# A change to a kernel

A Trainium2 kernel in Tile. Each change is traced through the code before it is run; then its result is given, and at the end why.

## The inputs

From the reference program:

~~~python
kernel_name = 'mk_seq_postln_d4_jaxref_r8_78e143'
~~~

The reference program's inputs, by name, type and shape:

~~~text
L0_attn_x: float32 [1, 1024, 256]
L0_attn_Wq: float32 [256, 2048]
L0_attn_Wk: float32 [256, 512]
L0_attn_Wv: float32 [256, 512]
L0_attn_Wo: float32 [2048, 256]
L0_attn_lam: float32 [16]
L0_ffn_Wr: float32 [256, 8]
L0_ffn_Wg: float32 [8, 256, 256]
L0_ffn_Wu: float32 [8, 256, 256]
L0_ffn_Wd: float32 [8, 256, 256]
L1_attn_Wq: float32 [256, 2048]
L1_attn_bq: float32 [2048]
L1_attn_Wk: float32 [256, 2048]
L1_attn_bk: float32 [2048]
L1_attn_Wv: float32 [256, 2048]
L1_attn_bv: float32 [2048]
L1_attn_Wo: float32 [2048, 256]
L1_attn_bo: float32 [256]
L1_ffn_w_gate_up: float32 [2048, 256]
L1_ffn_w_proj: float32 [256, 1024]
L2_attn_W_qkv: float32 [768, 256]
L2_attn_W_proj: float32 [256, 256]
L2_ffn_gate_W_packed: int32 [2048, 128]
L2_ffn_gate_scales: float32 [2048, 8]
L2_ffn_up_W_packed: int32 [2048, 128]
L2_ffn_up_scales: float32 [2048, 8]
L2_ffn_down_W_packed: int32 [256, 1024]
L2_ffn_down_scales: float32 [256, 64]
L3_attn_Wq: float32 [2048, 256]
L3_attn_Wk: float32 [512, 256]
L3_attn_Wv: float32 [512, 256]
L3_attn_Wo: float32 [256, 2048]
L3_attn_q_scale: float32 [128]
L3_attn_k_scale: float32 [128]
L3_ffn_router_w: float32 [64, 256]
L3_ffn_gate_up_proj: float32 [64, 128, 256]
L3_ffn_down_proj: float32 [64, 256, 64]
L3_ffn_shared_gate_w: float32 [64, 256]
L3_ffn_shared_up_w: float32 [64, 256]
L3_ffn_shared_down_w: float32 [256, 64]
L3_ffn_shared_expert_gate_w: float32 [1, 256]
~~~

## The kernel

This version passes the check below. Parts that the changes do not touch are left out, as marked.

~~~python
import math
from contextlib import ExitStack, contextmanager
import ml_dtypes
import numpy as np
import concourse.bass as bass
# ... lines 6 to 11 stand in the diff
BF16 = mybir.dt.bfloat16
I32 = mybir.dt.int32
U32 = mybir.dt.uint32
AF = mybir.ActivationFunctionType
ALU = mybir.AluOpType
AX = mybir.AxisListType
P = 128
T = 1024
NT = T // P
D = 256
NC = D // P
HALF = 512
# ... lines 24 to 29 stand in the diff
        self.count = 0
        sizes = {
            "const": 1, "state": 1, "w": 10, "st": 16,
        }
        self.pools = {
            n: ctx.enter_context(tc.tile_pool(name=n, bufs=b)) for n, b in sizes.items()
        }
        self.later = []
        self.pools["dram"] = ctx.enter_context(
            tc.tile_pool(name="dram", bufs=1, space=bass.MemoryType.DRAM)
# ... lines 40 to 42 left out
    def scope(self, wide=2, **sizes):
        with ExitStack() as ctx:
            for n, b in sizes.items():
                self.pools[n] = ctx.enter_context(
                    self.tc.tile_pool(name=f"{n}_{self.count}", bufs=b, reuse_waits="tile")
# ... lines 48 to 58 left out
    def tile(self, pool, shape, dtype=F32, tag=None, bufs=None):
        self.count += 1
        tag = tag or pool
        return self.pools[pool].tile(
            list(shape), dtype, tag=tag, name=f"{tag}_{self.count}", bufs=bufs
        )
    def wide(self):
        return self.tile("wide", [P, 2 * HALF])
    def bank(self):
        return self.tile("bank", [P, HALF])
    def weights(self, shape, source):
        t = self.tile("w", shape)
        self.nc.sync.dma_start(out=t, in_=source)
        return t
    def reload(self, stored, dtype=F32):
# ... lines 74 to 76 left out
    def constants(self):
        nc = self.nc
        def const(tag, shape, dtype=F32):
            return self.tile("const", shape, dtype, tag)
        self.ident = const("ident", [P, P])
# ... lines 82 to 89 left out
        self.ones = const("ones", [P, 1])
# ... lines 91 to 95 left out
        iota = const("iota_i", [P, 8], I32)
        nc.gpsimd.iota(iota, pattern=[[1, 8]], base=0, channel_multiplier=0)
# ... lines 98 to 100 left out
        nc.gpsimd.memset(self.minus_half, -0.5)
        self.eps = {}
        for e in (LN_EPS, float(np.finfo(np.float32).eps), 1e-6, 128e-6):
            self.eps[e] = const(f"eps{len(self.eps)}", [P, 1])
            nc.gpsimd.memset(self.eps[e], e)
# ... lines 106 to 111 stand in the diff
    def in_order(self, transfers=False):
        e = mybir.EngineType
        engines = {e.PE, e.Activation, e.DVE, e.Pool}
        return self.tc.manual_schedule(engines=engines | {e.SP} if transfers else engines)
    def xcols(self, c, lo, n):
        return self.xT[:, c, PAD + lo : PAD + lo + n]
    def project(self, out, weight, lo, n):
        for c in range(NC):
            self.nc.tensor.matmul(
                out, lhsT=weight(c), rhs=self.xcols(c, lo, n), start=c == 0, stop=c == NC - 1
            )
    def project_rows(self, out, weight, lo, n=P):
# ... lines 124 to 127 left out
    def transpose_two(self, t, split=False, parts=None):
        ps = self.bank()
        for c in range(NC):
            for i in range(2):
                at = (c * 2 + i) * P
# ... lines 133 to 136 left out
        ps = ps.rearrange("p (c n) -> p c n", c=NC)
# ... lines 138 to 145 left out
        for half in range(2):
            self.norm_half(half)
    def norm_half(self, half):
        tiles = range(4 * half, 4 * half + 4)
        stats = self.tile("st", [P, 4, 2])
        for t in tiles:
            self.add_stats(t, stats)
        rstd = self.rsqrt(stats[:, :, 1], 4, LN_EPS)
        for t in tiles:
            self.norm_tile(t, stats, rstd[:, t % 4 : t % 4 + 1])
    def add_stats(self, t, stats):
        six = self.tile("st", [P, 6])
        self.nc.vector.bn_stats(six, self.x[:, t, :])
        self.nc.vector.bn_aggr(stats[:, t % 4, :], six)
    def norm_tile(self, t, stats, rstd):
        self.nc.vector.tensor_scalar(
            self.x[:, t, :], self.x[:, t, :], stats[:, t % 4, 0:1], rstd, ALU.subtract, ALU.mult
        )
    def power(self, v, n, eps, scale=1.0, tag=None):
        r = self.tile("st", [P, n], tag=tag, bufs=tag and 4)
        self.nc.vector.tensor_scalar(r, v, scale, eps, ALU.mult, ALU.add)
        self.nc.gpsimd.tensor_tensor(r, r, self.minus_half.to_broadcast([P, n]), ALU.pow)
        return r
    def rsqrt(self, v, n, eps, scale=1.0, tag=None):
        r = self.tile("st", [P, n], tag=tag, bufs=tag and 4)
# ... lines 171 to 173 left out
    def gather(self, out, source, index):
        self.nc.gpsimd.indirect_dma_start(
            out=out, out_offset=None, in_=source,
            in_offset=bass.IndirectOffsetOnAxis(ap=index, axis=0),
        )
    def add_rows(self, t, y):
        self.nc.vector.tensor_tensor(self.x[:, t, :], y, self.x[:, t, :], ALU.add)
    def exp_scores(self, scores, n, scale=None, masked=False):
# ... lines 182 to 186 left out
        st = self.tile("st", [P, 3])
        top, total, low = (st[:, i : i + 1] for i in range(3))
# ... lines 189 to 192 left out
        probs = self.tile("p4", [P, 2 * HALF])
# ... lines 194 to 203 left out
        for lo in range(0, n, HALF):
# ... lines 205 to 215 left out
    LAG = 3
    def ffn(self, chunks, count, hidden, before=iter(()), lag=LAG):
        nc = self.nc
        acc = [self.wide() for _ in range(NC)]
        held = {}
        def add_up(i, half):
            size, gate, up, down, more = held[i] if half == 0 else held.pop(i)
            g, u = self.bank()[:size], self.bank()[:size]
            self.project(g, gate, half * HALF, HALF)
            next(before, None)
            self.project(u, up, half * HALF, HALF)
            next(before, None)
            h = hidden(g, u, half, more)
            for m in range(NC):
                nc.tensor.matmul(
                    acc[m][:, half * HALF : (half + 1) * HALF],
                    lhsT=down[:, m * P : (m + 1) * P], rhs=h, start=i == 0, stop=i == count - 1,
                )
        for i in range(count + lag):
            if i < count:
                held[i] = next(chunks)
                add_up(i, 0)
            if i == lag - 1:
                for _ in before:
                    pass
            if i >= lag:
                add_up(i - lag, 1)
            if i == count - 1:
                self.add_ffn(acc, 0)
        self.add_ffn(acc, 1)
    def add_ffn(self, acc, half, scale=None):
        nc = self.nc
        yT = [self.tile("p4", [P, HALF]) for _ in range(NC)]
# ... lines 249 to 272 left out
        lo = 32 * self.blocks[0] if slot else 0
        return slice(lo, lo + 32 * self.blocks[slot])
    def turn(self, probs, slot):
        k, n = self.k, self.blocks[slot] * P
        if slot == 0:
            self.turned = k.tile("turned", [P, k.turned])[:, : 4 * self.width]
        squares = self.turned.rearrange("p (b r) -> p b r", b=4)[:, :, self.columns(slot)]
        k.nc.vector.transpose(
            squares.rearrange("p b (k q) -> p b k q", q=32),
            probs[:, :n].rearrange("p (k i b) -> p b k i", b=4, i=32),
        )
        if slot == 1:
            for a in range(4):
                k.nc.sync.dma_start(
                    out=self.pt[:, a, : self.width],
                    in_=self.turned[a * 32 : a * 32 + 32, :].rearrange("i (b r) -> i b r", b=4),
                )
# ... lines 290 to 292 left out
        for lo in range(0, blocks, 4):
# ... lines 294 to 305 left out
        lo = 32 * self.blocks[0] if first else 0
# ... lines 307 to 317 left out
class Pipe:
    LAG = 5
    def __init__(self, k, base, slope, more):
        self.k, self.base, self.slope, self.more = k, base, slope, more
# ... lines 322 to 324 left out
        self.first, self.rest, self.queued, self.left = None, [], [], 0.0
    def then(self, steps):
        self.queued.append([self.LAG, steps])
    def unit(self, query, key, blocks, pair, slot, scale=None, masked=False):
        k = self.k
        before = self.norm()
        sc = k.scores(query, key, blocks * P, masked)
        probs, inv = k.exp_scores(sc, blocks * P, scale, masked)
# ... lines 333 to 338 left out
        before, self.first = self.first, None
# ... lines 340 to 343 left out
    def turn(self, before):
        if before:
            probs, _, _, pair, slot = before
            if pair.on_pe:
                self.turning.append(pair.turn_on_pe(probs, slot))
            else:
                pair.turn(probs, slot)
        for waiting in self.soon, self.queued:
            for q in waiting:
                q[0] -= 1
            while waiting and waiting[0][0] <= 0:
                self.rest.append(waiting.pop(0)[1])
# ... lines 356 to 390 left out
        rows = slice(h * 64, h * 64 + 64)
# ... lines 392 to 404 left out
    k.same = k.tile("mask", [P, P], BF16, tag="same")
    for h in (0, 64):
        rows = slice(h, h + 64)
# ... lines 408 to 414 left out
    table = k.tile("rope", [P, 2, T])
    wq, wo = [None] * 4, [None] * 4
    def load(g):
        cols = slice(g * 512, (g + 1) * 512)
        wq[g] = k.weights(
            [P, NC, 512], a["L0_attn_Wq"][:, cols].rearrange("(c p) f -> p c f", p=P)
        )
        wo[g] = k.weights(
            [P, 4, D], a["L0_attn_Wo"][cols, :].rearrange("(h p) m -> p h m", p=P)
        )
# ... lines 425 to 430 left out
    for pair in range(2):
# ... lines 432 to 439 left out
        parts = []
# ... lines 441 to 454 left out
        for rows, out in first:
            nc.gpsimd.tensor_tensor(out, x[rows, 0], y[rows, 1], ALU.subtract)
        for rows, out in second:
            nc.gpsimd.tensor_tensor(out, y[rows, 0], x[rows, 1], ALU.add)
        yield
    keys, queries = {}, {}
# ... lines 461 to 486 left out
        for pair in range(2):
# ... lines 488 to 492 left out
    wr = k.tile("const", [P, NC, 8], tag="wr")
    nc.sync.dma_start(out=wr, in_=a["L0_ffn_Wr"].rearrange("(c p) e -> p c e", p=P))
    k.moe_rows = k.tile("dram", [T, D], tag="moe_rows")
# ... lines 496 to 498 left out
        stats = k.tile("st", [P, 4, 2], tag="stats", bufs=2)
        for i in range(2):
            k.add_stats(t + i, stats)
        rstd = k.power(stats[:, t % 4 : t % 4 + 2, 1], 2, LN_EPS, tag="root")
# ... lines 503 to 512 left out
        ps = k.bank()[:, :16].rearrange("p (t e) -> p t e", t=2)
        for i in range(2):
            k.project_rows(ps[:, i, :], lambda c: wr[:, c, :], (t + i) * P)
        logits, top = (k.tile("st", [P, 2, 8]) for _ in range(2))
        which = k.tile("st", [P, 2, 8], U32)
# ... lines 518 to 527 left out
    closing = []
    def close_on():
        if closing and next(closing[0], k) is k:
            closing.pop(0)
    def make_values(t):
        vt = k.tile("v", [P, 512])
        ps = k.bank()
# ... lines 535 to 546 left out
        for _ in operands(*runs[0]):
# ... lines 548 to 589 left out
        rows = slice(r * 64, r * 64 + 64)
# ... lines 591 to 607 left out
    st = k.tile("st", [P, 5, 8])
    top, total = st[:, 0, :], st[:, 1, :]
# ... lines 610 to 622 left out
    by = total.rearrange("p (r f b) -> p r f b", r=2, f=2)
    factor, sums, norm = (st[:, 2 + i, :4].rearrange("p (r b) -> p r b", r=2) for i in range(3))
# ... lines 625 to 653 left out
    for at in range(4):
# ... lines 655 to 689 left out
    gu = k.tile("gu", [P, 8, NC, 512])
    wd = k.tile("wd", [P, 8, NC, D])
    rows = k.moe_rows
    results = k.tile("dram", [blocks * P, D], tag="moe_results")
# ... lines 694 to 702 left out
    def small(shape, dtype=F32):
        return k.tile("route", shape, dtype)
    before, all_ones = (k.tile("route", [P, P], BF16, tag=n, bufs=1) for n in ("before", "ones"))
# ... lines 706 to 710 left out
    count = k.tile("route", [P, P], I32, tag="count", bufs=1)
    nc.gpsimd.iota(count, pattern=[[1, P]], base=0, channel_multiplier=0)
    cols = k.tile("route", [P, P], tag="cols", bufs=1)
    nc.gpsimd.tensor_copy(cols, count)
    part = k.tile("route", [P, 1], I32, tag="part", bufs=1)
    nc.gpsimd.iota(part, pattern=[[1, 1]], base=0, channel_multiplier=1)
    place = k.tile("route", [P, 1], tag="place", bufs=1)
    nc.gpsimd.tensor_copy(place, part)
    mine = k.tile("route", [P, 2, NT, 8], tag="mine", bufs=1)
# ... lines 720 to 723 left out
    taken = small([P, NT + 1, 8], BF16)
# ... lines 725 to 736 left out
    number = small([P, 8], I32)
    nc.vector.tensor_scalar(number, rank[:, NT, :], 127.0, None, ALU.add)
    nc.vector.tensor_scalar(number, number, 7, None, ALU.logical_shift_right)
    sums = [small([P, 16]) for _ in range(4)]
# ... lines 741 to 743 left out
    for i, by in enumerate((1, 2, 4)):
# ... lines 745 to 747 left out
    ends, starts = sums[3][:, 8:], sums[3][:, 7:15]
    at = k.tile("route", [P, NT, 8], tag="at", bufs=1)
# ... lines 750 to 756 left out
    slot = small([P, 2 * NT])
    nc.vector.tensor_reduce(slot, mine.rearrange("p k t e -> p (k t) e"), axis=AX.X, op=ALU.add)
    slots = k.tile("const", [P, 2 * NT], I32, tag="slots")
    nc.vector.tensor_copy(slots, slot)
    column, block = small([P, 2 * NT], I32), small([P, 2 * NT], I32)
    nc.vector.tensor_scalar(column, slots, 127, None, ALU.bitwise_and)
    nc.vector.tensor_scalar(block, slots, 7, None, ALU.logical_shift_right)
    is_column = k.tile("route", [P, 2 * NT, P], BF16, tag="is_column", bufs=1)
    is_block = k.tile("route", [P, 2, NT, 2, blocks], BF16, tag="is_block", bufs=1)
    hit = k.tile("route", [P, 2, NT, blocks], tag="hit", bufs=1)
# ... lines 767 to 777 left out
    ps = k.bank()[:, : 2 * blocks].rearrange("p (i b) -> p i b", i=2)
# ... lines 779 to 788 left out
    passed = k.tile("route", [P, blocks, 7], tag="passed", bufs=1)
# ... lines 790 to 793 left out
    expert = small([P, blocks])
    nc.vector.tensor_reduce(expert, passed, axis=AX.X, op=ALU.add)
    experts = k.tile("route", [P, blocks], I32, tag="experts", bufs=1)
# ... lines 797 to 799 left out
    tokens = k.tile("route", [P, blocks], I32, tag="tokens", bufs=1)
# ... lines 801 to 807 left out
    taken_rows, xTs, hs, hTs = {}, {}, {}, {}
    for b in range(blocks):
        taken_rows[b] = k.tile("rows", [P, D])
        k.gather(taken_rows[b], rows, tokens[:, b : b + 1])
    def two_transposes(x):
        ps = k.bank()[:, :D]
# ... lines 814 to 817 left out
        xTs[b] = k.tile("xT", [P, NC, P])
        nc.vector.tensor_copy(xTs[b], two_transposes(taken_rows.pop(b)))
    def hidden(b):
        e = nc.tensor.value_load(experts[0:1, b : b + 1], min_val=0, max_val=7)
        ps, x = k.bank(), xTs.pop(b)
        for c in range(NC):
            nc.tensor.matmul(
                ps, lhsT=x[:, c, :], rhs=gu[:, bass.ds(e, 1), c, :],
                start=c == 0, stop=c == NC - 1,
            )
        s, h = k.tile("s", [P, D]), k.tile("h", [P, D])
        nc.scalar.activation(s, ps[:, :D], AF.Silu)
        nc.vector.scalar_tensor_tensor(h, s, 7.0, ps[:, D:], ALU.min, ALU.mult)
        hs[b] = e, h
    def turned_hidden(b):
        e, h = hs.pop(b)
        hTs[b] = e, k.tile("hT", [P, NC, P])
        nc.scalar.copy(hTs[b][1], two_transposes(h))
    def down(b):
        e, h = hTs.pop(b)
        ps = k.bank()[:, :D]
        for c in range(NC):
            nc.tensor.matmul(
                ps, lhsT=h[:, c, :], rhs=wd[:, bass.ds(e, 1), c, :],
                start=c == 0, stop=c == NC - 1,
            )
        y = k.tile("y", [P, D])
        nc.scalar.copy(y, ps)
        nc.sync.dma_start(out=results[b * P : (b + 1) * P, :], in_=y)
# ... lines 847 to 866 left out
    scale = 1.0 / math.sqrt(128)
# ... lines 868 to 872 left out
    wq, ws, queries, keys, values = [], {}, {}, {}, {}
    def load(g):
        cols = slice(g * 512, (g + 1) * 512)
        ws[g] = []
        for n in ("L1_attn_Wk", "L1_attn_Wv"):
            ws[g].append(
                k.weights([P, NC, 512], a[n][:, cols].rearrange("(c p) f -> p c f", p=P))
            )
            yield
        ws[g].append(
            k.weights([P, 4, D], a["L1_attn_Wo"][cols, :].rearrange("(h p) m -> p h m", p=P))
        )
        yield
# ... lines 886 to 892 left out
    for _ in load(0):
# ... lines 894 to 899 left out
        ps = k.bank()[:, :256]
        k.project(ps, lambda c: wq[j // 4][:, c, (j % 4) * P : (j % 4 + 1) * P], g * 256, 256)
        out = queries[g].rearrange("p h (t j) -> p h t j", j=16)[:, :, :, j]
        ps = ps.rearrange("p (h t) -> p h t", h=4)
        nc.scalar.activation(out, ps, AF.Identity, bias=scaled_bq[:, j : j + 1], scale=scale)
# ... lines 905 to 907 left out
        ps, at = k.bank(), 4 * g + h
# ... lines 909 to 915 left out
        ps = k.bank()
# ... lines 917 to 935 left out
        while piece not in done:
# ... lines 937 to 966 left out
        count = 4 * half + 2 * pair + 2
# ... lines 968 to 976 left out
        at = 4 * g + h
# ... lines 978 to 985 left out
    results, slots, prob = k.moe
    gathered = []
    closing = {}
    def add_results(t):
        closing[t] = k.tile("st", [P, 4, 2], tag="stats", bufs=2)
# ... lines 991 to 998 left out
        at = t % 4
        closing[t] = closing[t], k.rsqrt(closing[t][:, at : at + 2, 1], 2, LN_EPS)
# ... lines 1001 to 1073 left out
def ffn1_weights(k, a):
    k.ternary = []
    for j in range(2):
        for n in ("gate", "up", "down"):
            k.ternary.append(k.tile("dram", [P, 2, HALF], BF16, tag=f"ternary_{n}{j}"))
            for i in range(2):
                out = k.ternary[-1][:, i, :]
                if n == "down":
                    at = (4 * j + 2 * i) * P
                    rows = a["L1_ffn_w_proj"][at : at + 2 * P, :]
                    rows = rows.rearrange("(n p) h -> p n h", p=P)
                    yield ternary(k, rows, [P, 2, D], out)
                else:
# ... lines 1087 to 1095 stand in the diff
    squares = k.tile("p4", [P, T])
    acc = [k.wide() for _ in range(NC)]
    def project(out, weight, lo):
        for c in range(NC):
            for i, part in enumerate(xs):
                nc.tensor.matmul(
                    out, lhsT=weight[:, c, :], rhs=part[:, c, lo : lo + HALF],
                    start=c == i == 0, stop=c == i == 1,
                )
    def add_up(i, half):
        gate, up, down = tiles[i // 4 * 3 : i // 4 * 3 + 3]
        cols = slice(i % 4 * P, (i % 4 + 1) * P)
        down = down.rearrange("p a (b h) -> p (a b) h", b=2)[:, i % 4, :]
# ... lines 1109 to 1114 left out
        parts = [k.tile("t2", [P, HALF], F32R) for _ in range(2)]
# ... lines 1116 to 1129 left out
    def finish(half):
        ps = k.bank()[:, :4]
        for i in range(4):
            at = (4 * half + i) * P
# ... lines 1134 to 1146 left out
def attn2(k, a):
# ... lines 1148 to 1156 left out
    ones = []
    for pair in range(2):
        mark = k.tile("st", [P, 1])
        nc.vector.tensor_reduce(
            mark, k.ident.rearrange("p (h i) -> p h i", h=2)[:, :, 2 * pair : 2 * pair + 2],
            axis=AX.XY, op=ALU.add,
        )
        ones.append(k.tile("tops", [P, P], F32R, tag=f"ones{pair}", bufs=1))
# ... lines 1165 to 1482 left out
def ffn2_weights(k, a):
    nc = k.nc
    k.dequantized = []
    work = [(j, n) for j in range(4) for n in ("gate", "up", "down")]
    def load_codes(j, n):
        packed = k.tile("prep", [P, HALF], I32, tag="packed", bufs=1)
        if n != "down":
            source = a[f"L2_ffn_{n}_W_packed"][:, j * 512 : (j + 1) * 512]
            nc.gpsimd.dma_start(out=packed, in_=source)
        else:
            source = a["L2_ffn_down_W_packed"][2 * j * P : (2 * j + 2) * P, :]
# ... lines 1494 to 1539 left out
            nc.gpsimd.dma_start(out=k.dequantized[-1][:, i, :], in_=out)
            if i == 1 and after:
                yield
                scales = load_scales(*after)
            yield
def ffn2(k, a):
# ... lines 1546 to 1551 stand in the diff
            down = down.rearrange("p i (n h) -> p i n h", n=2)
            for n in range(2):
                for i in range(2):
                    units = slice(n * 256 + i, (n + 1) * 256, 2)
                    yield (
                        P, lambda c, w=gate, s=units: w[:, c, s],
                        lambda c, w=up, s=units: w[:, c, s], down[:, i, n, :], None,
                    )
    def hidden(g, u, half, more):
        t, h = (k.tile("t2", [P, HALF]) for _ in range(2))
        nc.scalar.activation(t, g, AF.Square)
        nc.vector.tensor_scalar(t, t, 0.044715, 1.0, ALU.mult, ALU.add)
        nc.vector.tensor_tensor(t, g, t, ALU.mult)
        nc.scalar.activation(t, t, AF.Tanh, scale=0.7978845608028654)
        nc.vector.scalar_tensor_tensor(h, t, 1.0, g, ALU.add, ALU.mult)
        nc.vector.scalar_tensor_tensor(h, h, 0.5, u, ALU.mult, ALU.mult)
        return h
    k.ffn(chunks(), 16, hidden)
def attn3(k, a):
# ... lines 1571 to 1580 left out
    def load(g):
        cols = slice(g * 512, (g + 1) * 512)
        ws[g] = [
            k.weights([P, NC, 512], a["L3_attn_Wq"][:, cols].rearrange("(c p) f -> p c f", p=P))
        ]
        yield
        ws[g].append(
            k.weights([P, 4, D], a["L3_attn_Wo"][cols, :].rearrange("(h p) m -> p h m", p=P))
        )
# ... lines 1590 to 1608 stand in the diff
        yield
        ps = k.bank()[:, :130].rearrange("p (t e) -> p t e", t=2)
        for i in range(2):
# ... lines 1612 to 1619 stand in the diff
        nc.scalar.activation(gate, ps[:, :, 64], AF.Exp, scale=-1.0)
        yield
        nc.vector.tensor_reduce(total, probs, axis=AX.X, op=ALU.add)
        nc.vector.reciprocal(inv, total)
        nc.vector.tensor_tensor(probs, probs, inv.unsqueeze(2).to_broadcast(shape), ALU.mult)
# ... lines 1625 to 1649 stand in the diff
    ones = k.tile("const", [P, 32], tag="ones32")
    nc.gpsimd.memset(ones, 1.0)
    raw, total, keys, values, queries, factors = {}, {}, {}, {}, {}, {}
    def make_rows(t):
        half = t // 4
        if t % 4 == 0:
            raw[half], total[half] = k.tile("raw", [P, 4, 512]), k.tile("st", [P, 16])
        ps = k.bank()
        k.project_rows(ps, lambda c: wk[:, c, :], t * P)
        rows = raw[half][:, t % 4, :]
        nc.scalar.copy(rows, ps)
        waste = k.tile("t2", [P, P], tag="waste", bufs=1)
# ... lines 1662 to 1666 left out
    def norm_rows(t):
        half, at = t // 4, t % 4
# ... lines 1669 to 1673 left out
    def make_keys(half, h):
        if half == 0:
            keys[h] = k.tile("k", [P, T])
# ... lines 1677 to 1706 left out
    def make_factors(g, half):
        sums, ps = added.pop((g, half)), k.bank()
# ... lines 1709 to 1768 left out
    def add_up(g, b, oT):
        project_heads(k, b, oT, ws[g][1])
        if g == 3:
            if b % 4 == 0:
                stats[b // 4] = k.tile("st", [P, 4, 2], tag="stats", bufs=2)
# ... lines 1774 to 1779 left out
    with k.in_order(transfers=True):
        for g in range(4):
            for b in range(NT):
# ... lines 1783 to 1789 left out
                for h in range(4):
# ... lines 1791 to 1793 left out
                    pipe.unit(
                        queries[g, b // 4, h][:, b % 4 * P : (b % 4 + 1) * P],
                        lambda lo, n: keys[g][:, lo : lo + n], b + 1, pair, h % 2,
                        factors[g, b // 4][:, b % 4 * 4 + h : b % 4 * 4 + h + 1], g == 3,
                    )
                    if h % 2:
                        pipe.then(attend(g, b, h // 2, pair))
                    close_on()
                    summed.clear()
# ... lines 1803 to 1855 stand in the diff
        with k.scope(**SCOPES[stage]):
            mine = {ffn0: (), attn1: (), ffn1: (), ffn2: (), attn2: (0, 2), attn3: (0, 2), ffn3: ()}
            for t in mine.get(stage, range(0, NT, 2)):
                k.transpose_two(t)
# ... lines 1860 to 1870 stand in the diff
    )
    angle = inv[:, None] * np.arange(T, dtype=np.float32)[None, :]
    cos, sin = np.cos(angle).astype(np.float32), np.sin(angle).astype(np.float32)
    return np.concatenate([cos, cos]), np.concatenate([sin, sin])
def laid_out(inputs):
    a = {n: np.asarray(v) for n, v in inputs.items()}
    a["L0_attn_x"] = a["L0_attn_x"].reshape(T, D)
    a["rope_cos"], a["rope_sin"] = rope_tables()
    wq = a["L0_attn_Wq"].reshape(D, 8, 2, 2, 64)
    a["L0_attn_Wq"] = wq.transpose(0, 1, 3, 2, 4).reshape(D, 2048)
    wk = a["L0_attn_Wk"].reshape(D, 2, 2, 2, 64)
# ... lines 1882 to 1887 left out
    for i, n in enumerate(("Wq", "Wk", "Wv")):
        a[f"L2_attn_{n}"] = qkv[i * D : (i + 1) * D].T
    padded = np.zeros((16, 32, D), np.float32)
    padded[:, :16] = a["L2_attn_W_proj"].T.reshape(16, 16, D)
    a["L2_attn_W_proj"] = padded.reshape(512, D)
    for n in ("gate", "up", "down"):
        for w in ("W_packed", "scales"):
            a[f"L2_ffn_{n}_{w}"] = a[f"L2_ffn_{n}_{w}"].T
    for n in ("Wq", "Wk", "Wv", "Wo"):
        a[f"L3_attn_{n}"] = a[f"L3_attn_{n}"].T
    for n in ("q_scale", "k_scale"):
# ... lines 1899 to 1908 stand in the diff
    a["L3_ffn_shared_down"] = a.pop("L3_ffn_shared_down_w").T
    return {n: np.ascontiguousarray(v) for n, v in a.items()}
def kernel(**inputs):
    import concourse.bacc as bacc
    from concourse.bass_utils import run_bass_kernel_spmd
    arrays = {f"in_{n}_dram": v for n, v in laid_out(inputs).items()}
    nc = bacc.Bacc("TRN2", target_bir_lowering=False, num_devices=1)
    a = {
        n[3:-5]: nc.dram_tensor(n, v.shape, mybir.dt.from_np(v.dtype), kind="ExternalInput").ap()
# ... lines 1918 to 1924 left out
~~~

## The check

Each version is built for the chip and then run in the instruction-level simulator with its race detector on. The run must end, and the outputs must be finite and agree with the reference within bounds. A version can fail by a data race, a semaphore race, a deadlock, NaN or inf, wrong values, a read of memory that it has not written, or a refusal by the build. The simulator fills memory that was never written with NaN and refuses most reads of bytes that still belong to an earlier tile. Tile gives a tile its slot at its first write; tiles of one tag take their slots in the order in which the code first writes them, while other ready work may be reordered; a deadlock over slots is found when the kernel is built.

## Change 1, to the kernel above

~~~diff
--- before.py
+++ after.py
@@ -6,6 +6,7 @@
 import concourse.tile as tile
 from concourse import mybir
 from concourse._compat import with_exitstack
+from concourse.bass_types import dram_disjoint_views
 from concourse.masks import make_causal_mask, make_identity
 F32 = mybir.dt.float32
 F32R = mybir.dt.float32r
@@ -24,6 +25,11 @@
 PAD = 64
 NEG = -1e30
 LN_EPS = 1e-5
+E3 = 64
+K3 = 8
+REGION = T
+ROW = D + 3 * K3
+ALWAYS, MOST = 20, 59
 class Kit:
     def __init__(self, ctx, tc):
         self.tc, self.nc = tc, tc.nc
@@ -106,6 +112,11 @@
         self.x = self.tile("state", [P, NT, D], tag="x")
         self.xT = self.tile("state", [P, NC, PAD + T], tag="xT")
         nc.gpsimd.memset(self.xT[:, :, :PAD], 0.0)
+    def scatter(self, views, index, source):
+        self.nc.gpsimd.indirect_dma_start(
+            out=views.pop(), out_offset=bass.IndirectOffsetOnAxis(ap=index, axis=0),
+            in_=source, in_offset=None,
+        )
     def catch_up(self):
         while self.later:
             self.later.pop(0)()
@@ -1087,9 +1098,21 @@
                     at = (j + (2 if n == "up" else 0)) * 512
                     rows = a["L1_ffn_w_gate_up"][i * P : (i + 1) * P, at : at + 512]
                     yield ternary(k, rows, [P, 512], out)
+def clear_rows(k, experts):
+    if not hasattr(k, "table"):
+        k.table = k.tile("dram", [E3 * REGION, ROW], tag="table")
+        k.places = dram_disjoint_views(k.table, NT * K3)
+    zero = k.tile("zero", [P, REGION // P * ROW])
+    k.nc.gpsimd.memset(zero, 0.0)
+    for e in experts:
+        rows = k.table[e * REGION : (e + 1) * REGION, :]
+        k.nc.gpsimd.dma_start(
+            out=rows.rearrange("(p r) w -> p (r w)", p=P), in_=zero
+        )
 def ffn1(k, a):
     nc = k.nc
     tiles = [k.reload(t, F32R) for t in k.ternary]
+    clear_rows(k, range(16))
     xs = [k.tile("parts", [P, NC, T], F32R) for _ in range(2)]
     for t in range(0, NT, 2):
         k.transpose_two(t, parts=xs)
@@ -1546,6 +1569,7 @@
     nc = k.nc
     for t in (4, 6):
         k.transpose_two(t, split=True)
+    clear_rows(k, range(16, E3))
     def chunks():
         for j in range(4):
             gate, up, down = (k.reload(t) for t in k.dequantized[3 * j : 3 * j + 3])
@@ -1590,19 +1614,35 @@
         yield
     for _ in load(0):
         pass
-    wr = k.tile("w", [P, NC, 65])
+    book = k.tile("w", [P, 2 * HALF])
+    wr = book[:, :130].rearrange("p (c e) -> p c e", c=NC)
+    base, dest = book[:, 130:194], book[:, 194:202]
+    before, all_ones = (
+        book[:, n : n + 64].bitcast(BF16) for n in (202, 266)
+    )
+    k.book, k.base, k.gate = book, base, book[:, 330:338]
     nc.sync.dma_start(
         out=wr[:, :, :64], in_=a["L3_ffn_router_w"].rearrange("(c p) e -> p c e", p=P)
     )
     nc.sync.dma_start(out=wr[:, :, 64], in_=a["L3_ffn_shared_expert_gate_w"])
-    k.factors = k.tile("dram", [65, T], tag="factors")
+    nc.sync.dma_start(out=book[:, 130:202], in_=a["L3_ffn_places"])
+    nc.sync.dma_start(out=book[:, 202:330].bitcast(BF16), in_=a["L3_ffn_marks"])
     k.closing, stats = [], {}
     def close(t):
         at = t % 4
         rstd = k.power(stats[t // 4][:, at : at + 2, 1], 2, LN_EPS, tag="root")
         yield
+        work = k.tile("w", [P, 2 * HALF])
+        def part(lo, n):
+            return work[:, lo : lo + 2 * n].rearrange("p (i n) -> p i n", i=2)
+        rows, probs, comb, order = part(0, ROW), part(560, 64), part(688, 64), part(912, 8)
+        taken = work[:, 816:912].bitcast(BF16).rearrange("p (i e) -> p i e", i=3)
+        place = part(928, 8).bitcast(I32)
+        shape = [P, 2, 64]
         for i in range(2):
             k.norm_tile(t + i, stats[t // 4], rstd[:, i : i + 1])
+        nc.scalar.copy(rows[:, :, :D], k.x[:, t : t + 2, :])
+        nc.vector.memset(taken[:, 2, :], 0.0)
         yield
         yield
         k.transpose_two(t)
@@ -1612,8 +1652,6 @@
             k.project_rows(ps[:, i, :], lambda c: wr[:, c, :], (t + i) * P)
         logits, st = ps[:, :, :64], k.tile("st", [P, 4, 2], tag="route", bufs=2)
         low, total, inv, gate = (st[:, i, :] for i in range(4))
-        probs, rest = (k.tile("t2", [P, 2, 64]) for _ in range(2))
-        shape = [P, 2, 64]
         nc.vector.tensor_reduce(low, logits, axis=AX.X, op=ALU.max, negate=True)
         nc.vector.tensor_tensor(probs, logits, low.unsqueeze(2).to_broadcast(shape), ALU.add)
         nc.scalar.activation(probs, probs, AF.Exp)
@@ -1625,25 +1663,59 @@
         for i in range(2):
             top = k.tile("st", [P, 8])
             nc.vector.max(top, probs[:, i, :])
-            nc.vector.match_replace(rest[:, i, :], top, probs[:, i, :], 0.0)
+            nc.vector.match_replace(comb[:, i, :], top, probs[:, i, :], -1.0)
         yield
-        nc.vector.tensor_tensor(probs, probs, rest, ALU.subtract)
+        nc.vector.tensor_scalar(taken[:, :2, :], comb, 0.0, None, ALU.is_lt)
+        ps = k.bank()[:, :192].rearrange("p (i e) -> p i e", i=3)
+        nc.tensor.matmul(
+            ps, lhsT=before, rhs=taken, start=True, stop=False, skip_group_check=True
+        )
+        nc.tensor.matmul(
+            ps[:, 1:, :], lhsT=all_ones, rhs=taken[:, 0, :].unsqueeze(1).to_broadcast(shape),
+            start=False, stop=False, skip_group_check=True,
+        )
+        nc.tensor.matmul(
+            ps[:, 2, :], lhsT=all_ones, rhs=taken[:, 1, :], start=False, stop=True,
+            skip_group_check=True,
+        )
+        nc.vector.tensor_tensor(probs, probs, taken[:, :2, :], ALU.mult)
         nc.vector.tensor_reduce(total, probs, axis=AX.X, op=ALU.add)
         nc.vector.reciprocal(inv, total)
-        comb = k.tile("t2", [P, 2, 65])
+        nc.vector.tensor_tensor(comb, probs, inv.unsqueeze(2).to_broadcast(shape), ALU.mult)
+        yield
         nc.vector.tensor_tensor(
-            comb[:, :, :64], probs, inv.unsqueeze(2).to_broadcast(shape), ALU.mult
-        )
+            probs, ps[:, :2, :], base.unsqueeze(1).to_broadcast(shape), ALU.add
+        )
+        nc.vector.tensor_tensor(probs, probs, taken[:, :2, :], ALU.mult)
+        nc.vector.tensor_tensor(base, ps[:, 2, :], base, ALU.add)
+        for i in range(2):
+            nc.vector.max(order[:, i, :], probs[:, i, :])
+        nc.vector.tensor_scalar(place, order, -1.0, None, ALU.add)
+        nc.vector.tensor_scalar(
+            rows[:, :, D : D + K3].bitcast(I32), place, 10, None, ALU.logical_shift_right
+        )
+        for i in range(2):
+            nc.vector.tensor_scalar(
+                rows[:, i, D + K3 : D + 2 * K3], dest, float((t + i) * P * K3), None, ALU.add
+            )
         nc.vector.tensor_scalar(gate, gate, 1.0, None, ALU.add)
-        nc.vector.reciprocal(comb[:, :, 64], gate)
+        nc.vector.reciprocal(k.gate[:, t : t + 2], gate)
         yield
-        yield
-        ps = k.bank()[:65, : 2 * P]
+        shape = [P, K3, 64]
         for i in range(2):
-            nc.tensor.transpose(ps[:, i * P : (i + 1) * P], comb[:, i, :], k.ident)
-        combT = k.tile("t2", [65, 2 * P])
-        nc.vector.tensor_copy(combT, ps)
-        nc.sync.dma_start(out=k.factors[:, t * P : (t + 2) * P], in_=combT)
+            eq = k.tile("t2", [P, K3, 64])
+            nc.vector.tensor_tensor(
+                eq, probs[:, i, :].unsqueeze(1).to_broadcast(shape),
+                order[:, i, :].unsqueeze(2).to_broadcast(shape), ALU.is_equal,
+            )
+            nc.vector.tensor_tensor(
+                eq, eq, comb[:, i, :].unsqueeze(1).to_broadcast(shape), ALU.mult
+            )
+            nc.vector.tensor_reduce(rows[:, i, D + 2 * K3 :], eq, axis=AX.X, op=ALU.add)
+            for n in range(K3):
+                k.scatter(k.places, place[:, i, n : n + 1], rows[:, i, :])
+                if n % 2:
+                    yield
     def close_on():
         if k.closing and next(k.closing[0], k) is k:
             k.closing.pop(0)
@@ -1803,53 +1875,293 @@
                     pipe.fill()
         for _ in pipe.drain():
             close_on()
+        while k.closing:
+            close_on()
+def shared_expert(k, gate_up, down):
+    nc = k.nc
+    g, u = k.bank(), k.bank()
+    for j, ps in enumerate((g, u)):
+        for c in range(NC):
+            for half in range(2):
+                nc.tensor.matmul(
+                    ps[64 * half : 64 * half + 64, :],
+                    lhsT=gate_up[:, c, 64 * j : 64 * j + 64],
+                    rhs=k.xcols(c, half * HALF, HALF), start=c == 0, stop=c == NC - 1,
+                )
+    h = k.tile("shared", [P, HALF])
+    nc.scalar.activation(h, g, AF.Silu)
+    nc.vector.tensor_tensor(h, h, u, ALU.mult)
+    for t in range(4):
+        ys = k.wide()
+        for half in range(2):
+            rows = slice(64 * half, 64 * half + 64)
+            nc.tensor.matmul(
+                ys[:, half * HALF : half * HALF + D], lhsT=h[rows, t * P : (t + 1) * P],
+                rhs=down[rows, :], start=True, stop=True,
+            )
+        for half in range(2):
+            at = 4 * half + t
+            nc.vector.scalar_tensor_tensor(
+                k.x[:, at, :], ys[:, half * HALF : half * HALF + D], k.gate[:, at : at + 1],
+                k.x[:, at, :], ALU.mult, ALU.add,
+            )
+def more_blocks(k, ids, column):
+    nc = k.nc
+    def small(shape, dtype=F32):
+        return k.tile("route", shape, dtype)
+    sums = [small([P, 32 + E3]) for _ in range(2)]
+    for t in sums:
+        nc.vector.memset(t[:, :32], 0.0)
+    many, number, count = small([P, E3], I32), small([P, E3]), small([P, E3])
+    nc.vector.tensor_scalar(many, k.base, -66.0, None, ALU.add)
+    nc.vector.scalar_tensor_tensor(count, ids, -float(REGION), many, ALU.mult, ALU.add)
+    nc.vector.tensor_scalar(many, count, 0.0, None, ALU.max)
+    nc.vector.tensor_scalar(many, many, 6, None, ALU.logical_shift_right)
+    nc.vector.tensor_copy(number, many)
+    nc.vector.tensor_copy(sums[0][:, 32:], number)
+    for i, by in enumerate((1, 2, 4, 8, 16, 32)):
+        a, b = sums[i % 2], sums[1 - i % 2]
+        nc.vector.tensor_tensor(b[:, 32:], a[:, 32:], a[:, 32 - by : 32 + E3 - by], ALU.add)
+    ends = sums[0][:, 32:]
+    passed = small([P, E3])
+    nc.vector.tensor_scalar(passed, ends, column, None, ALU.is_le)
+    expert, start, held, row = (small([P, 1]) for _ in range(4))
+    nc.vector.tensor_reduce(expert, passed, axis=AX.X, op=ALU.add)
+    nc.vector.tensor_tensor(passed, passed, number, ALU.mult)
+    nc.vector.tensor_reduce(start, passed, axis=AX.X, op=ALU.add)
+    nc.vector.tensor_scalar(held, expert, E3 - 1.0, None, ALU.min)
+    nc.vector.tensor_scalar(start, start, column, -1.0, ALU.subtract, ALU.mult)
+    nc.vector.tensor_scalar(start, start, 13.0, 64.0, ALU.min, ALU.mult)
+    nc.vector.tensor_scalar(row, held, float(REGION), float(P), ALU.mult, ALU.add)
+    nc.vector.tensor_tensor(row, row, start, ALU.add)
+    ps = k.bank()[:1, : 2 * P]
+    for n, t in enumerate((held, row)):
+        nc.tensor.matmul(ps[:, n * P : (n + 1) * P], lhsT=t, rhs=k.ident, start=True, stop=True)
+    where = k.tile("route", [1, 2 * P], I32, tag="where", bufs=1)
+    nc.vector.tensor_copy(where, ps)
+    ps = k.bank()[:, :64]
+    for h in range(2):
+        nc.tensor.matmul(
+            ps[64 * h : 64 * h + 64, :], lhsT=expert.to_broadcast([P, 64]),
+            rhs=k.ident[:, h::2], start=True, stop=True,
+        )
+    keys = k.tile("route", [P, 64], tag="keys", bufs=1)
+    nc.vector.tensor_copy(keys, ps)
+    longest = k.tile("route", [1, 1], I32, tag="longest", bufs=1)
+    nc.vector.tensor_copy(longest, ends[:1, E3 - 1 :])
+    return where, keys, longest
 def ffn3(k, a):
     nc = k.nc
-    def chunks():
-        gu = wd = None
-        for p in range(32):
-            if p % 2 == 0:
-                gu = k.weights(
-                    [P, NC, 512],
-                    a["L3_ffn_gate_up"][:, p * 256 : (p + 2) * 256].rearrange(
-                        "(c p) f -> p c f", p=P
-                    ),
+    shared = k.weights([P, NC, P], a["L3_ffn_shared_gate_up"].rearrange("(c p) f -> p c f", p=P))
+    shared_down = k.tile("w", [P, D])
+    for half in range(2):
+        nc.sync.dma_start(out=shared_down[64 * half : 64 * half + 64, :], in_=a["L3_ffn_shared_down"])
+    table = k.tile("route", [P, E3 + 1 + E3 + MOST], tag="table", bufs=1)
+    nc.sync.dma_start(out=table, in_=a["L3_ffn_table"])
+    ids, column, spare = table[:, :E3], table[:, E3 : E3 + 1], table[:, E3 + 1 :]
+    gu = k.tile("gu", [P, 32, 2, NC, P])
+    wd = k.tile("wd", [P, 32, D])
+    for lo in range(0, 32, 2):
+        nc.sync.dma_start(
+            out=gu[:, lo : lo + 2].rearrange("p e h c n -> p (e h c n)"),
+            in_=a["L3_ffn_gate_up"][:, lo * 512 : (lo + 2) * 512],
+        )
+        if lo % 4 == 0:
+            nc.sync.dma_start(
+                out=wd[:, lo : lo + 4],
+                in_=a["L3_ffn_down"][lo * P : (lo + 4) * P, :].rearrange("(e p) n -> p e n", p=P),
+            )
+    results = k.tile("dram", [NT * P * K3 + (E3 + MOST) * P, D], tag="results")
+    views = dram_disjoint_views(results, E3 + MOST)
+    regions = k.table.rearrange("(e r) w -> e r w", r=REGION)
+    loads, xTs, hTs, found, own = {}, {}, {}, {}, {}
+    def load(u):
+        xr = loads[u] = k.tile("xr", [P, 2, ROW])
+        if u < 32:
+            nc.sync.dma_start(
+                out=xr, in_=regions[2 * u : 2 * u + 2, :P, :].rearrange("e p w -> p e w")
+            )
+            return
+        own[u] = k.tile("few", [P, 2, NC, P]), k.tile("few_down", [64, 2, D])
+        for h in range(2):
+            b = 2 * (u - 32) + h
+            row = nc.sync.value_load(
+                where[:, P + b : P + b + 1], min_val=0, max_val=E3 * REGION - 64
+            )
+            nc.sync.dma_start(
+                out=xr[64 * h : 64 * h + 64, 0, :], in_=k.table[bass.ds(row, 64), :]
+            )
+            e = nc.sync.value_load(where[:, b : b + 1], min_val=0, max_val=E3 - 1)
+            nc.sync.dma_start(
+                out=own[u][0][:, h].rearrange("p c n -> p (c n)"),
+                in_=a["L3_ffn_gate_up"][:, bass.ds(e * D, D)],
+            )
+            nc.sync.dma_start(
+                out=own[u][1][:, h, :], in_=a["L3_ffn_down"][bass.ds(e * 64, 64), :]
+            )
+    def turn(u):
+        xr, n = loads[u], 2 if u < 32 else 1
+        ps = k.bank()[:, : NC * n * P]
+        for c in range(NC):
+            for h in range(n):
+                at = (c * n + h) * P
+                nc.tensor.transpose(ps[:, at : at + P], xr[:, h, c * P : (c + 1) * P], k.ident)
+        xTs[u] = k.tile("xT", [P, NC, 2, P])
+        nc.vector.tensor_copy(
+            xTs[u].rearrange("p c h n -> p c (h n)")[:, :, : n * P],
+            ps.rearrange("p (c n) -> p c n", c=NC),
+        )
+    def find(u):
+        xr, n = loads.pop(u), 2 if u < 32 else 1
+        xr = xr[:, :n, :]
+        mine = ids[:, 2 * u : 2 * u + 2] if u < 32 else keys[:, u - 32 : u - 31]
+        waste = spare[:, 2 * u : 2 * u + 2] if u < 32 else spare[:, u + 32 : u + 33]
+        eq, both = k.tile("sel", [P, n, K3]), k.tile("sel", [P, n, 2, K3])
+        pair, off, index = (k.tile("sel", s) for s in ([P, n, 2], [P, n], [P, n]))
+        index = index.bitcast(I32)
+        nc.vector.tensor_tensor(
+            eq, xr[:, :, D : D + K3].bitcast(I32),
+            mine.unsqueeze(2).to_broadcast([P, n, K3]), ALU.is_equal,
+        )
+        nc.vector.tensor_tensor(
+            both, xr[:, :, D + K3 :].rearrange("p h (w k) -> p h w k", k=K3),
+            eq.unsqueeze(2).to_broadcast([P, n, 2, K3]), ALU.mult,
+        )
+        nc.vector.tensor_reduce(pair, both, axis=AX.X, op=ALU.add)
+        nc.vector.scalar_tensor_tensor(
+            off, pair[:, :, 0], 0.0, waste, ALU.is_equal, ALU.mult
+        )
+        nc.vector.scalar_tensor_tensor(index, pair[:, :, 0], -1.0, off, ALU.add, ALU.add)
+        found[u] = index, pair
+    def hidden(u):
+        xT, ps = xTs.pop(u), k.bank()
+        n = P if u < 32 else 64
+        ps = ps[:, : 2 * n].rearrange("p (j n) -> p j n", j=2)
+        s = k.tile("s", [P, n])
+        if u < 32:
+            for j in range(2):
+                for c in range(NC):
+                    for h in range(2):
+                        nc.tensor.matmul(
+                            ps[64 * h : 64 * h + 64, j, :],
+                            lhsT=gu[:, u, h, c, 64 * j : 64 * j + 64], rhs=xT[:, c, h, :],
+                            start=c == 0, stop=c == NC - 1,
+                        )
+            nc.scalar.activation(s, ps[:, 0, :], AF.Silu)
+            hT = k.tile("hT", [P, P])
+            nc.vector.tensor_tensor(hT, s, ps[:, 1, :], ALU.mult)
+            hTs[u] = hT
+            return
+        for c in range(NC):
+            for h in range(2):
+                nc.tensor.matmul(
+                    ps[64 * h : 64 * h + 64].rearrange("p j n -> p (j n)"),
+                    lhsT=xT[:, c, 0, 64 * h : 64 * h + 64], rhs=own[u][0][:, h, c, :],
+                    start=c == 0, stop=c == NC - 1,
                 )
-            if p % 4 == 0:
-                wd = k.weights([P, 4, D], a["L3_ffn_down"][:, p * D : (p + 4) * D])
-            at = (p % 2) * 256
-            yield (
-                P, lambda c, w=gu, s=slice(at, at + P): w[:, c, s],
-                lambda c, w=gu, s=slice(at + P, at + 2 * P): w[:, c, s], wd[:, p % 4, :], p,
-            )
-        gu = k.weights([P, NC, P], a["L3_ffn_shared_gate_up"].rearrange("(c p) f -> p c f", p=P))
-        wd = k.weights([64, D], a["L3_ffn_shared_down"])
-        yield (64, lambda c: gu[:, c, :64], lambda c: gu[:, c, 64:], wd, 32)
-    def hidden(g, u, half, p):
-        n = g.shape[0]
-        by = k.tile("by", [P, HALF])[:n]
-        rows = k.factors[2 * p : 2 * p + n // 64, half * HALF : (half + 1) * HALF]
-        nc.gpsimd.dma_start(out=by, in_=rows.unsqueeze(1).to_broadcast([n // 64, 64, HALF]))
-        s, h = (k.tile("t2", [P, HALF])[:n] for _ in range(2))
-        nc.scalar.activation(s, g, AF.Silu)
-        nc.vector.tensor_tensor(h, s, u, ALU.mult)
-        nc.vector.tensor_tensor(h, by, h, ALU.mult)
-        return h
-    k.ffn(chunks(), 33, hidden, (step for steps in k.closing for step in steps), lag=4)
+        nc.scalar.activation(s, ps[:, 0, :], AF.Silu)
+        hTs[u] = k.tile("h", [P, 64])
+        nc.vector.tensor_tensor(hTs[u], s, ps[:, 1, :], ALU.mult)
+    def turn_hidden(u):
+        if u < 32:
+            return
+        ps = k.bank()[:64, :P]
+        nc.tensor.transpose(ps, hTs[u], k.ident)
+        hTs[u] = k.tile("hT", [P, P])
+        nc.vector.tensor_copy(hTs[u][:64, :], ps)
+    def down(u):
+        hT, ys = hTs.pop(u), k.wide()
+        index, pair = found.pop(u)
+        yt = k.tile("y", [P, 2, D])
+        for h in range(2):
+            rows = slice(64 * h, 64 * h + 64)
+            if u < 32:
+                nc.tensor.matmul(
+                    ys[:, h * HALF : h * HALF + D], lhsT=hT[rows, :], rhs=wd[rows, u, :],
+                    start=True, stop=True,
+                )
+            else:
+                nc.tensor.matmul(
+                    ys[rows, :D], lhsT=hT[:64, rows], rhs=own[u][1][:, h, :],
+                    start=True, stop=True,
+                )
+        for h in range(2 if u < 32 else 1):
+            nc.scalar.activation(
+                yt[:, h, :], ys[:, h * HALF : h * HALF + D], AF.Copy, scale=pair[:, h, 1:2]
+            )
+            k.scatter(views, index[:, h : h + 1], yt[:, h, :])
+    AHEAD = 3
+    def run(lo, hi):
+        for u in range(lo, lo + AHEAD):
+            load(u)
+        turn(lo)
+        for u in range(lo, hi + 2):
+            if u + AHEAD < hi:
+                load(u + AHEAD)
+            if u + 1 < hi:
+                turn(u + 1)
+            if u < hi:
+                find(u)
+                hidden(u)
+            if lo < u <= hi:
+                turn_hidden(u - 1)
+            if lo < u - 1:
+                down(u - 2)
+    with k.in_order(transfers=True):
+        shared_expert(k, shared, shared_down)
+        where, keys, longest = more_blocks(k, ids, column)
+        run(0, 32 + ALWAYS)
+    many = nc.values_load(longest, min_val=0, max_val=2 * MOST)
+    with k.tc.If(many > 2 * ALWAYS):
+        with k.in_order(transfers=True):
+            run(32 + ALWAYS, 32 + MOST)
+    def parts(t):
+        for i in range(2):
+            r = k.tile("w", [P, 4, D])
+            rows = results[t * P * K3 : (t + 1) * P * K3, :].rearrange(
+                "(p i r) d -> i p r d", p=P, i=2
+            )
+            nc.sync.dma_start(out=r, in_=rows[i])
+            yield r
+    for t in range(0, NT, 2):
+        stats = k.tile("st", [P, 4, 2], tag="stats", bufs=2)
+        for i in range(2):
+            r0, r1 = parts(t + i)
+            if i == 0:
+                nc.vector.tensor_tensor(r0, r0, r1, ALU.add)
+                y = k.tile("y", [P, D], tag="sum", bufs=2)
+                nc.vector.tensor_reduce(y, r0.rearrange("p r d -> p d r"), axis=AX.X, op=ALU.add)
+            else:
+                y = k.bank()[:, :D]
+                for n in range(8):
+                    nc.tensor.matmul(
+                        y, lhsT=k.ident, rhs=(r0, r1)[n // 4][:, n % 4, :], start=n == 0,
+                        stop=n == 7,
+                    )
+            k.add_rows(t + i, y)
+            k.add_stats(t + i, stats)
+        rstd = k.power(stats[:, t % 4 : t % 4 + 2, 1], 2, LN_EPS, tag="root")
+        for i in range(2):
+            k.norm_tile(t + i, stats, rstd[:, i : i + 1])
+        nc.sync.dma_start(
+            out=k.out[t * P : (t + 2) * P, :].rearrange("(t p) d -> p t d", p=P),
+            in_=k.x[:, t : t + 2, :],
+        )
 STAGES = (attn0, ffn0, attn1, ffn1, attn2, ffn2, attn3, ffn3)
 SCOPES = {
     attn0: dict(wide=2, mask=1, rope=1, k=6, v=16, q=4, t=4, e=3, diff=4, turned=2, pt=3, ot=3),
     ffn0: dict(wide=0, gu=1, wd=1, route=8, rows=6, xT=3, s=3, h=3, hT=3, y=4, prep=1),
     attn1: dict(q=2, k=5, v=11, pt=2, p4=2, turned=2, ot=7, bv=1, prep=1),
-    ffn1: dict(p4=4, t2=15, parts=2),
+    ffn1: dict(p4=4, t2=15, parts=2, zero=1),
     attn2: dict(wide=3, q=4, k=4, v=2, pt=3, ot=6, tops=2, parts=6),
-    ffn2: dict(p4=3, t2=8),
+    ffn2: dict(p4=3, t2=8, zero=1),
     attn3: dict(q=12, k=4, v=8, pt=2, p4=2, turned=2, ot=3, t2=4, raw=2),
-    ffn3: dict(p4=4, t2=8, by=8),
+    ffn3: dict(gu=1, wd=1, route=16, shared=1, xr=4, xT=2, sel=24, s=2, h=2, hT=3, y=3, few=3, few_down=3),
 }
 @with_exitstack
 def four_layers(ctx: ExitStack, tc: tile.TileContext, a, out):
     k = Kit(ctx, tc)
+    k.out = out
     nc = tc.nc
     nc.sync.dma_start(out=k.x, in_=a["L0_attn_x"].rearrange("(t p) d -> p t d", p=P))
     for stage in STAGES:
@@ -1860,11 +2172,6 @@
             stage(k, a)
             if stage == attn1:
                 k.layernorm()
-    for half in range(2):
-        nc.sync.dma_start(
-            out=out[half * HALF : (half + 1) * HALF, :].rearrange("(t p) d -> p t d", p=P),
-            in_=k.x[:, 4 * half : 4 * half + 4, :],
-        )
 def rope_tables():
     inv = (1.0 / 10000.0 ** (np.arange(0, 128, 2, dtype=np.float32) / np.float32(128))).astype(
         np.float32
@@ -1899,10 +2206,20 @@
         a[f"L3_attn_{n}"] = a[f"L3_attn_{n}"].reshape(P, 1)
     a["L3_ffn_router_w"] = a["L3_ffn_router_w"].T
     a["L3_ffn_shared_expert_gate_w"] = a["L3_ffn_shared_expert_gate_w"].reshape(NC, P).T
-    gate_up = a.pop("L3_ffn_gate_up_proj").reshape(32, 2, 2, 64, D)
-    a["L3_ffn_gate_up"] = gate_up.transpose(4, 0, 2, 1, 3).reshape(D, 64 * P)
-    down = a.pop("L3_ffn_down_proj").reshape(32, 2, D, 64)
-    a["L3_ffn_down"] = down.transpose(1, 3, 0, 2).reshape(P, 32 * D)
+    gate_up = a.pop("L3_ffn_gate_up_proj").reshape(32, 2, 2, 64, NC, P)
+    a["L3_ffn_gate_up"] = gate_up.transpose(5, 0, 1, 4, 2, 3).reshape(P, 64 * D)
+    lane = np.arange(P, dtype=np.float32)[:, None]
+    experts = np.arange(E3, dtype=np.float32)[None, :]
+    a["L3_ffn_places"] = np.concatenate(
+        [experts * REGION + 1 + 0 * lane, lane * K3 + np.arange(1, K3 + 1, dtype=np.float32)], 1
+    )
+    a["L3_ffn_marks"] = np.concatenate(
+        [np.triu(np.ones((P, P)), 1), np.ones((P, P))], 1
+    ).astype(ml_dtypes.bfloat16)
+    spare = np.arange(NT * K3, NT * K3 + E3 + MOST, dtype=np.float32)[None, :] * P + lane + 1
+    a["L3_ffn_table"] = np.concatenate([experts + 0 * lane, lane, spare], 1)
+    down = a.pop("L3_ffn_down_proj")
+    a["L3_ffn_down"] = down.transpose(0, 2, 1).reshape(64 * E3, D)
     a["L3_ffn_shared_gate_up"] = np.concatenate(
         [a.pop("L3_ffn_shared_gate_w"), a.pop("L3_ffn_shared_up_w")]
     ).T
~~~

### Trace

1. Hunks in order.
- Import of `dram_disjoint_views`; constants `E3=64`, `K3=8`, `REGION=1024`, `ROW=280`, `ALWAYS, MOST = 20, 59`.
- `scatter`: a GpSimd indirect DMA into `views.pop()`.
- `clear_rows`: DRAM `table` [65536, 280], 64 views, SBUF tile `zero` [128, 2240]; experts 0-15 cleared in `ffn1`, 16-63 in `ffn2`.
- `attn3`: `book` (tag `w`) holds `wr`, `base`, `dest`, marks, `k.gate`; `factors` removed.
- `close`: `work` (tag `w`), three counting matmuls into one bank, 16 scatters per call; all closings drain inside `attn3`.
- New `shared_expert`, `more_blocks`, `ffn3` (resident `gu`, `wd`; `results`; `tc.If`; output store).
- `SCOPES`, `k.out`, final store removed, new host layouts.

2. Slices of `book` and `work`. `book`: `wr` 0:130, `base` 130:194, `dest` 194:202, marks 202:330 (256 bf16, matching the [128, 256] source), gate 330:338. `work`: rows 0:560, probs 560:688, comb 688:816, taken 816:912, order 912:928, place 928:944. No overlap, all below 1024. `taken[:, 2]` is memset and `taken[:, :2]` written before the first matmul. All of `rows` (x, expert ids, destinations, weights) is written before its scatter.

3. Do the three matmuls count correctly? The first, `start=True`, writes all 192 columns and sets their bits, so the later two accumulate. `before[p,m]=1` for p<m. Section 0 is the exclusive prefix of tile t; section 1 adds the total of tile t; section 2 is 0 plus both totals. `base` starts at e·1024+1, so `place = order-1` lies in e·1024 .. e·1024+1023 and `>>10` returns e. Selected values are positive and distinct, so `max` finds eight and `is_equal` picks one weight each. Destinations: p·8+n+1+(t+i)·1024, from 1 to 8192. Scatters: 4 closings × 16 = 64 views, used up exactly.

4. Slots of tag `w`, bufs=10. `book` now lives until `shared_expert` and `more_blocks`. Each tile is at most 4 KiB per partition, the size of the existing [P, NC, 512]. In `attn3` the printed holders are `book`, two `ws` tiles per group and `work`; the `wk` and value loads are left out, so that count cannot be finished. In `ffn3`: `book`, `shared`, `shared_down`, then pairs of `r`, each freed by its sum. Tile hands out free slots, so a long-lived `book` blocks one of ten.

5. SBUF in `ffn3`, per partition: `gu` 65536, `wd` 32768, `w` 40960, x 8192, xT 8704, `xr` 4×2240=8960, `xT` 4096, `few` 6144, `few_down` 6144, `y` 6144+2048, `route` about 6144+2600, `sel` 3072, `shared` 2048, s/h/hT about 3100. That is about 202 KiB raw, 206,660 bytes, before `const` and `st`, against about 212,992. The `where` tile (1024), `table` (752) and `keys` (256) are inside the 2600. `const` adds `ident` 512 and other tiles, part of them left out, and `st` about 16 slots of at most 160 bytes plus small tags, near 3,000. The printed parts fit with roughly 2 to 3 KiB of margin; the total cannot be closed.

6. `more_blocks`. After the closings `base` = e·1024+1+c. `many = base-66`, `count = c-65`; blocks needed are ceil((c-128)/64) = floor((c-65)/64). c=128: 63>>6=0; c=129: 1; c=1024: 14, so the offset cap 13 reaches row 128+832+64=1024. Six prefix passes end in `sums[0]`. The largest total of extra blocks is below 8192/64 less the 128 free rows of each user: eight full experts give 112, under 2·59=118. For unused block numbers, `expert`=64, `held`=63, and `keys`=64 matches no id, so `eq` is zero and the row goes to a spare place with weight 0. `k.ident[:, h::2]` gives block 2j+h to partition half h at column j, matching `b = 2*(u-32)+h`.

7. `find` and spare rows. Spare column k gives (64+k)·128+p+1; index = -1+that, at most 186·128+127 = 23935, below 8192+123·128 = 23936. Extras use columns u+32, 64..122. Scatters: 64+59=123 views. Could a token's row match for a wrong expert? Only through `mine`, and a row in region e holds e exactly once. Cleared rows give destination 0 and weight 0, also for expert 0. All 8192 real rows are written once.

8. Uninitialised reads for u≥32: `xr[:, 0]` is filled by both halves; `turn` and `find` use n=1; `hidden` reads `xT[:, c, 0, ...]`; `down` reads `hT[:64]` and `ys[:, :D]`, all written.

9. PSUM. In `shared_expert` and `hidden` the two halves go to quadrants 0-1 and 2-3, which the Trainium skill (PSUM — Partial Sum Buffer) calls independent groups. In `hidden`, j=1 clears bits only after j=0 has finished. The row-tile matmuls of `down` and `shared_expert` write different banks of the wide tile (`h*HALF`). Extras in `down` share row tile 0. The final identity sum starts at n=0.

10. Slot counts in `run`. `xr`: at trip u, loads u..u+3 are live, four of four; u-1 was released by `find(u-1)`. `sel`: `index` and `pair` live two trips, five tiles a trip, about nine of 24. `hT` for u<32: u, u-1, u-2 live, three of three. `few`, bufs=3: `load(u+3)` stands before `hidden(u)`. At trip 32, `own[32]`, `own[33]`, `own[34]` (loaded on trips 29-31) are held and `load(35)` needs a fourth; `hidden(32)` frees one, needing only `turn(32)`. The SP queue stalls, but TensorE can run `turn(33)` and `hidden(32)` without it.

11. `few_down`, bufs=3, is read only in `down(u)`, issued at trip u+2. At trip 32 `load(35)` writes `own[35][1]` and needs the slot of 32, freed by `down(32)` at trip 34. With `in_order(transfers=True)` SP and PE keep code order. Before `down(32)` PE runs `turn(33)` (trip 32), `turn(34)` (trip 33), `turn(35)` (trip 34). `turn(35)` reads both halves of `xr` 35. In `load(35)` SP issues for h=0: `xr` half 0, `own[0]`, `own[1]`; only then h=1's `xr` half. So the h=1 load sits behind the `few_down` write, which needs `down(32)`, which sits behind `turn(35)` on PE, which needs the h=1 load. Slots hold 32, 33, 34, whose readers all come later on PE. The cycle is closed.

12. DRAM ordering. The scatters go through disjoint views, the clears and later loads through `k.table` and `results`; whether Tile links a view to its parent is not printed and the Trainium skill does not say. The `results` reads follow the `If` block. A race here is possible only at run time.

13. Weighing. Step 11 is a slot cycle fixed by code order on SP and PE, in `run(0, 52)`, independent of data, and found at build. The tight SBUF total of step 5 is a possible earlier refusal, the ordering of step 12 a later possibility. The forecast is a deadlock over the `few_down` slots.

Verdict before the run: it deadlocks (chance of passing: 6 in 100).

### Result

The version deadlocked.

~~~text
DeadlockException: Deadlock detected!
Tile few_down_3936_15958 (needed by I-15979, InstDMACopy from kernel.py::1999) is waiting for a slot of tag 'few_down' of pool 'few_down_3482' (bufs=3); all of that tag's slots are held by few_down_3891_15699, few_down_3906_15786, few_down_3921_15873.
If the tiles on a line above must be live at the same time, raise bufs= for their tag or give some of them another tag.
  line 2238, in kernel: with tile.TileContext(nc) as tc:
~~~

## Trying a fix

Step 11 found this fault: `few_down_3936_15958` is the tile of `load(35)`, and holders 3891, 3906 and 3921 are those of units 32, 33 and 34. A repair must put both `xr` halves ahead of the `few_down` write on SP; splitting the loop does so without SBUF.

~~~diff
--- before.py
+++ after.py
@@ -1992,4 +1992,6 @@
                 out=xr[64 * h : 64 * h + 64, 0, :], in_=k.table[bass.ds(row, 64), :]
             )
+        for h in range(2):
+            b = 2 * (u - 32) + h
             e = nc.sync.value_load(where[:, b : b + 1], min_val=0, max_val=E3 - 1)
             nc.sync.dma_start(
~~~

`turn(35)` then needs only transfers ahead of the stalled write, so PE reaches `down(32)` and frees the slot; every later unit, and the run inside `tc.If`, follows the same pattern. `few` needs only `hidden(u - 3)`, which also stays reachable. No tile or byte is added. What remains is a fault the deadlock hid: the ordering of the DRAM views, or the conditional block. A pass is more likely than not. Chance of passing: 72 in 100.

The patched version passed the check.

The run confirms that, for the check, splitting the loop cures the deadlock with `few_down=3`; the patched version was not run on a chip. The full prefetch distance is not restored: on SP the `few_down` write of `load(u)` still waits for `down(u - 3)`, and `load(u + 1)` queues behind it. By the same order `few_down=4` would break the cycle, at 2048 more bytes per partition; that was not tried. So the cycle can be broken without putting both `xr` halves ahead of the `few_down` write, which the text before the run says a repair must do; whether a fourth slot fits in SBUF is not shown.

## Why change 1 failed

The deciding rule combines two facts: a tile holds its slot from its first write to the end of its last use, and `in_order(transfers=True)` keeps code order on SP and PE. A stalled write therefore must not stand ahead of a load that the releasing reader's own queue needs first. Before the change `ffn3` streamed its weights through tag `w` with ten slots, and its printed lines put no `in_order` around that stream.

On a chip. The build stops while the instructions are being ordered, so no program exists and nothing reaches a chip.

The trace in hindsight. Step 11 decided it, and the run of the patched version bears it out.

Step 6 is false on the largest total of extra blocks: eight full experts give 112, but nine experts can give 118 (eight with 897 rows and 13 blocks each, one with 961 rows and 14 blocks, 8137 of the 8192 rows). That equals 2·59, so the blocks still fit, with none to spare.

Step 5 also puts the `route` tiles with tags of their own at about 2600 bytes, but the printed ones (`where`, `table`, `keys` and `longest`) come to 2036 before padding, so its sum is some 500 bytes too high. The step rested on left-out `const` tiles; the patched version adds no tile and was built, so the space suffices. Step 4 rested on left-out lines and step 12 on how Tile orders views, which is not printed; the patched version keeps that code, and the check found no fault there.

To carry over. When a hand-ordered software pipeline adds a pool tag that takes one tile a trip, count the trips from the tile's first write, which the prefetch distance puts early, to its last reader, both ends included, and compare that with `bufs`. If it is short, check whether the stalled write blocks, on its in-order queue, a load needed ahead of the releasing reader.
